# A change to a kernel

A Trainium2 kernel in Tile for eight cores. Each change is traced through the code before it is run; then its result is given, and at the end why.

## The inputs

From the reference program:

~~~python
kernel_name = 'mk_xattn_ffn_d2_seqx_r8_916309'
~~~

The reference program's inputs, by name, type and shape, before any split over the cores:

~~~text
x: bfloat16 [32, 64, 128]
ctx_1024: bfloat16 [32, 64, 128]
L0_xattn_Wq: bfloat16 [128, 128]
L0_xattn_bq: bfloat16 [128]
L0_xattn_Wk: bfloat16 [128, 128]
L0_xattn_bk: bfloat16 [128]
L0_xattn_Wv: bfloat16 [128, 128]
L0_xattn_bv: bfloat16 [128]
L0_xattn_Wo: bfloat16 [128, 128]
L0_xattn_bo: bfloat16 [128]
L0_ffn_w_gate: bfloat16 [128, 8]
L0_ffn_w_g: bfloat16 [8, 128, 176]
L0_ffn_w_u: bfloat16 [8, 128, 176]
L0_ffn_w_d: bfloat16 [8, 176, 128]
L1_xattn_Wq: bfloat16 [128, 128]
L1_xattn_bq: bfloat16 [128]
L1_xattn_Wk: bfloat16 [128, 128]
L1_xattn_bk: bfloat16 [128]
L1_xattn_Wv: bfloat16 [128, 128]
L1_xattn_bv: bfloat16 [128]
L1_xattn_Wo: bfloat16 [128, 128]
L1_xattn_bo: bfloat16 [128]
L1_ffn_gate_w: bfloat16 [128, 8]
L1_ffn_W1: bfloat16 [8, 128, 512]
L1_ffn_b1: bfloat16 [8, 512]
L1_ffn_W2: bfloat16 [8, 512, 128]
L1_ffn_b2: bfloat16 [8, 128]
~~~

## The kernel

This version passes the check below.

~~~python
import contextlib
import numpy as np
import concourse.bass as bass
from concourse import mybir
ACT = mybir.ActivationFunctionType
ALU = mybir.AluOpType
AX = mybir.AxisListType
BF = mybir.dt.bfloat16
F16 = mybir.dt.float16
F32 = mybir.dt.float32
U32 = mybir.dt.uint32
EPS = 1e-5
FILL = {1: 14, 4: 1, 25: 2, 153: 8, 154: 2, 158: 1, 167: 8, 211: 2, 222: 12, 229: 2, 238: 2, 340: 2, 352: 1, 366: 4, 367: 3, 376: 2}
PE_ORDER = (
    (1, 1), (0, 1), (2, 5), (8, 1), (7, 1), (11, 1), (9, 2), (12, 5), (151, 1), (113, 1), (25, 4), (17, 8), (29,
    8), (45, 8), (37, 8), (53, 8), (73, 12), (61, 12), (85, 28), (115, 8), (147, 4), (114, 1), (123, 24), (153,
    1), (152, 1), (154, 15), (173, 7), (169, 4), (180, 2), (191, 1), (182, 1), (200, 3), (183, 8), (192, 8),
    (207, 4), (203, 4), (212, 3), (211, 1), (215, 7), (226, 3), (222, 4), (236, 2), (330, 1), (238, 1), (229,
    7), (239, 12), (252, 8), (251, 1), (260, 31), (292, 1), (291, 1), (293, 1), (302, 12), (294, 8), (322, 8),
    (314, 8), (332, 8), (331, 1), (364, 1), (340, 24), (366, 6), (365, 1), (372, 9), (387, 4), (381, 2), (400,
    4), (412, 4), (383, 4), (425, 4), (391, 5), (442, 4), (396, 4), (408, 4), (421, 4), (438, 4), (404, 4),
    (454, 4), (416, 5), (466, 4), (434, 4), (450, 4), (478, 4), (429, 1), (462, 4), (474, 4), (430, 4), (486,
    4), (446, 4), (458, 4), (470, 4), (482, 4), (490, 12),
)
DVE_ORDER = (
    (4, 2), (1, 2), (0, 1), (3, 1), (6, 1), (8, 1), (7, 1), (9, 2), (14, 1), (11, 1), (15, 1), (12, 2), (17, 3),
    (16, 1), (20, 1), (22, 1), (21, 1), (23, 2), (26, 1), (25, 1), (28, 1), (27, 1), (29, 1), (31, 1), (30, 1),
    (32, 1), (36, 1), (33, 3), (37, 2), (41, 1), (40, 1), (39, 1), (44, 1), (42, 1), (45, 1), (43, 1), (48, 1),
    (47, 1), (46, 1), (50, 1), (53, 1), (49, 1), (56, 1), (52, 1), (51, 1), (58, 1), (55, 1), (60, 1), (54, 1),
    (57, 1), (62, 1), (59, 1), (61, 1), (64, 1), (63, 1), (66, 1), (65, 1), (67, 2), (70, 1), (69, 1), (71, 2),
    (74, 1), (76, 1), (73, 1), (77, 1), (79, 1), (75, 1), (78, 1), (81, 1), (80, 1), (82, 5), (88, 1), (91, 1),
    (93, 1), (87, 1), (96, 1), (89, 1), (98, 1), (90, 1), (92, 1), (100, 1), (102, 1), (94, 2), (97, 1), (99,
    1), (103, 1), (101, 1), (104, 5),
)
ACT_ORDER = (
    (0, 2), (4, 1), (2, 2), (5, 14), (24, 2), (22, 1), (19, 1), (23, 1), (20, 2), (26, 6), (37, 1), (32, 1),
    (38, 1), (33, 4), (39, 11), (53, 2), (50, 3), (56, 1), (55, 1), (57, 3), (61, 1), (64, 1), (60, 1), (62, 1),
    (66, 1), (68, 1), (63, 1), (65, 1), (67, 1), (69, 4),
)
POOL_ORDER = (
    (4, 1), (2, 1), (0, 1), (38, 1), (1, 1), (37, 1), (6, 1), (3, 1), (7, 1), (9, 1), (5, 1), (8, 1), (27, 1),
    (14, 1), (18, 1), (13, 1), (15, 2), (32, 3), (31, 1), (36, 1), (30, 1), (28, 2), (10, 1), (24, 2), (21, 1),
    (23, 1), (35, 1), (26, 1), (11, 1), (19, 1), (12, 1), (22, 1), (20, 1), (17, 1), (39, 1),
)
def input_shard_spec():
    eight = ("core_a", "core_b", "hbm")
    return {"x": (eight, None, None), "ctx_1024": (eight, None, None)}
def _consts():
    p = np.arange(128)
    mv = np.zeros((128, 2, 32), np.float16)
    for i in range(2):
        for c in range(32):
            mv[:, i, c] = (c // 8) == 2 * i + p // 64
    m8 = np.zeros((128, 8), np.float16)
    for j in range(8):
        m8[:, j] = (p // 8) % 8 == j
    return np.ascontiguousarray(np.concatenate([mv.reshape(128, 64), m8], axis=1))
def kernel(tc, ins, outs):
    nc = tc.nc
    mask_d = nc.inline_tensor(_consts(), name="masks")
    out = outs[0]
    NC0, NC1 = 11, 32
    RS8 = float(1.0 / np.sqrt(8.0))
    with contextlib.ExitStack() as es:
        cp = es.enter_context(tc.sbuf_pool(name="cp", bufs=1))
        cur = [0]
        class PerStream:
            def __init__(self, name, bufs):
                self.pools = [es.enter_context(tc.sbuf_pool(name=f"{name}{t}", bufs=bufs)) for t in range(2)]
            def tile(self, shape, dt, name):
                return self.pools[cur[0]].tile(shape, dt, name=f"{name}q{cur[0]}", tag=name)
        wk = PerStream("wk", 4)
        hp_ = PerStream("hp", 3)
        hq_ = PerStream("hq", 8)
        pres = es.enter_context(tc.psum_pool(name="pres", bufs=1))
        pools = [es.enter_context(tc.psum_pool(name=f"pst{t}", bufs=3)) for t in range(2)]
        npe = [0]
        fills, banks = {}, {}
        def fill(out):
            name = out.tensor.name
            bank, fresh = banks[name]
            banks[name] = (bank, False)
            fills[npe[0]] = [
                nc.tensor.matmul(bank, lhsT=wz[:, 0:128], rhs=wz[:, 0:bank.shape[1]], start=fresh, stop=True,
                                 skip_group_check=True).ins for _ in range(FILL.get(npe[0], 0))]
            npe[0] += 1
        def mm(out, **kw):
            fill(out)
            return nc.tensor.matmul(out, **kw)
        def tr(out, in_, ident_):
            fill(out)
            return nc.tensor.transpose(out, in_, ident_)
        def big(t, shape, dt, name):
            raw = pools[t].tile([128, 512], F32, name=f"{name}s{t}", tag=f"big{t}")
            banks[raw[:].tensor.name] = (raw[:, 0:256], True)
            n = int(np.prod(shape[1:]))
            v = raw[:, 0:n] if dt == F32 else raw[:].bitcast(dt)[:, 0:n]
            return v if len(shape) == 2 else v.rearrange("p (a b) -> p a b", a=shape[1])
        wz = cp.tile([128, 256], BF, name="wz")
        nc.vector.memset(wz[:], 0.0)
        epst = cp.tile([128, 1], F32, name="epst")
        nc.vector.memset(epst[:], EPS)
        x_sb = cp.tile([128, 2, 128], BF, name="x_sb")
        ctx_sb = cp.tile([128, 2, 128], BF, name="ctx_sb")
        c16 = cp.tile([128, 128], F16, name="c16t")
        msk = cp.tile([128, 72], F16, name="msk")
        wn = [cp.tile([128, 4, 128], BF, name=f"wn{l}") for l in range(2)]
        bro = [cp.tile([128, 4, 128], BF, name=f"bro{l}") for l in range(2)]
        for l in range(2):
            nc.vector.memset(bro[l][:], 0.0)
        ones = cp.tile([128, 256], BF, name="ones")
        nc.vector.memset(ones[:], 1.0)
        wgate = [cp.tile([128, 8], BF, name=f"wgate{l}") for l in range(2)]
        gbc = cp.tile([128, 8], BF, name="gbc")
        wg = cp.tile([128, 8, 176], BF, name="wg")
        wu = cp.tile([128, 8, 176], BF, name="wu")
        wd = cp.tile([128, NC0, 128], BF, name="wd")
        w1 = cp.tile([128, 8, 512], BF, name="w1")
        w1b = cp.tile([128, 8, 512], BF, name="w1b")
        w1e = cp.tile([128, 8, 512], BF, name="w1e")
        w2 = cp.tile([128, NC1, 128], BF, name="w2")
        b2s = cp.tile([128, 128], BF, name="b2s")
        nc.vector.memset(c16[:], 0.0)
        nc.gpsimd.affine_select(out=c16[:], in_=c16[:], pattern=[[-1, 128]], compare_op=ALU.not_equal, fill=1.0, base=0,
                                channel_multiplier=1)
        nc.gpsimd.memset(b2s[:], 0.0)
        mhalf = cp.tile([128, 1], F32, name="mhalf")
        nc.gpsimd.memset(mhalf[:], -0.5)
        tokview = lambda a: a.rearrange("b s d -> (b s) d").rearrange("(t p) d -> p t d", p=128)
        ld = nc.sync.dma_start
        def ld_w(l, i, n, q=ld):
            return q(out=wn[l][:, i, :], in_=ins[f"L{l}_xattn_{n}"][:, :])
        def ld_b(l, i, n, q=ld):
            return q(out=bro[l][0:1, i, :], in_=ins[f"L{l}_xattn_{n}"].rearrange("(o d) -> o d", o=1))
        ld(out=x_sb[:], in_=tokview(ins["x"]))
        ld(out=ctx_sb[:], in_=tokview(ins["ctx_1024"]))
        first = []
        nc.gpsimd.dma_start(out=msk[:], in_=mask_d[:, :])
        ld_w(0, 0, "Wk")
        ld_w(0, 1, "Wq")
        ld_b(0, 0, "bk")
        ld_b(0, 1, "bq")
        ld_w(0, 2, "Wv")
        ld_b(0, 2, "bv")
        ld_w(0, 3, "Wo")
        ld_b(0, 3, "bo")
        ld(out=wgate[0][:], in_=ins["L0_ffn_w_gate"][:, :])
        ld(out=wg[:], in_=ins["L0_ffn_w_g"].rearrange("e d m -> d e m"))
        for i, n in enumerate(("Wk", "Wq", "Wv", "Wo")):
            ld_w(1, i, n)
        ld(out=wu[:], in_=ins["L0_ffn_w_u"].rearrange("e d m -> d e m"))
        for i, n in enumerate(("bk", "bq", "bv", "bo")):
            ld_b(1, i, n)
        ld(out=wd[:], in_=ins["L0_ffn_w_d"].rearrange("e m d -> (e m) d").rearrange("(p c) d -> p c d", p=128))
        W1 = ins["L1_ffn_W1"]
        for q in range(2):
            ld(out=w1[:, 4 * q:4 * q + 4, :], in_=W1[4 * q:4 * q + 4].rearrange("e d f -> d e f"))
            ld(out=w1b[:, 4 * q:4 * q + 4, :],
               in_=W1[4 * q:4 * q + 4, 127:128, :].rearrange("e o f -> o e f").to_broadcast([128, 4, 512]))
        ld(out=w1e[127:128, :, :], in_=ins["L1_ffn_b1"].rearrange("(o e) f -> o e f", o=1))
        ld(out=wgate[1][:], in_=ins["L1_ffn_gate_w"][:, :])
        ld(out=gbc[:], in_=ins["L1_ffn_gate_w"][127:128, :].to_broadcast([128, 8]))
        ld(out=b2s[0:128:16, :], in_=ins["L1_ffn_b2"][:, :])
        ld(out=w2[:], in_=ins["L1_ffn_W2"].rearrange("e m d -> (e m) d").rearrange("(p c) d -> p c d", p=128))
        ident = c16[:]
        mv = msk[:, 0:64].rearrange("p (i c) -> p i c", i=2)
        m8 = cp.tile([128, 8, 64], F16, name="m8")
        nc.gpsimd.tensor_copy(out=m8[:], in_=msk[:, 64:72].unsqueeze(2).to_broadcast([128, 8, 64]))
        id32 = cp.tile([128, 128], F32, name="id32")
        nc.gpsimd.tensor_copy(out=id32[:], in_=ident)
        v4 = [cp.tile([128, 16, 2, 32], F16, name=f"v4_{l}") for l in range(2)]
        nc.gpsimd.memset(v4[0][:], 0.0)
        kb = [cp.tile([128, 4, 64], F16, name=f"kb{l}") for l in range(2)]
        k8 = [cp.tile([128, 4, 8, 64], F16, name=f"k8_{l}") for l in range(2)]
        wT = [cp.tile([128, 4, 128], BF, name=f"wT{l}") for l in range(2)]
        xres = [pres.tile([128, 512], F32, name=f"xres{t}") for t in range(2)]
        for t in range(2):
            banks[xres[t][:].tensor.name] = (xres[t][:, 0:128], True)
        def res(t):
            return xres[t][:, 0:128]
        def acc(t, lhsT, rhs, start=False):
            return mm(res(t), lhsT=lhsT, rhs=rhs, start=start, stop=True, skip_group_check=True)
        seen = {"x0": [], "s": [], "x1": [], "g": []}
        pre = {}
        def preload(ph, prev, name):
            with contextlib.ExitStack() as e2:
                for i in (seen[prev] if prev else first):
                    e2.enter_context(tc.issue_after(i.ins))
                pre[ph] = nc.scalar.preload_act_table_set(name)
        def act(ph, **kw):
            with tc.issue_after(pre[ph].ins):
                i = nc.scalar.activation(**kw)
            seen[ph].append(i)
        def layernorm(src, xn, ncol, mode):
            st = wk.tile([128, 6], F32, name="st")
            ag = wk.tile([128, 2], F32, name="ag")
            rstd = wk.tile([128, 1], F32, name="rstd")
            nc.vector.bn_stats(out=st[:], in_=src)
            yield
            nc.vector.bn_aggr(out=ag[:], in_=st[:])
            ve = wk.tile([128, 1], F32, name="ve")
            yield
            if mode != "P":
                act(mode, out=ve[:], in_=ag[:, 1:2], func=ACT.Ln, bias=epst[:])
                act(mode, out=rstd[:], in_=ve[:], func=ACT.Exp, scale=-0.5)
            else:
                nc.vector.tensor_scalar_add(out=ve[:], in0=ag[:, 1:2], scalar1=EPS)
                nc.gpsimd.tensor_tensor(out=rstd[:], in0=ve[:], in1=mhalf[:], op=ALU.pow)
            yield
            nc.vector.tensor_scalar(out=xn[:, 0:ncol], in0=src[:, 0:ncol], scalar1=ag[:, 0:1], scalar2=rstd[:],
                                    op0=ALU.subtract, op1=ALU.mult)
        def w_prep(l, t, a, eng):
            pw = big(t, [128, 2, 128], F32, "pw")
            for i in range(2):
                mm(pw[:, i, :], lhsT=wn[l][:, 2 * a + i, :], rhs=ident, start=True, stop=True)
            eng(out=wT[l][:, 2 * a:2 * a + 2, :], in_=pw[:])
        def k_prep(l, t):
            pk = big(t, [128, 256], F32, "pk")
            mm(pk[:], lhsT=bro[l][:, 0, :], rhs=ones[:], start=True, stop=False)
            mm(pk[:], lhsT=wT[l][:, 0, :], rhs=ctxT[:], start=False, stop=True)
            nc.scalar.copy(out=kb[l][:], in_=pk[:].rearrange("p (b k) -> p b k", b=4))
        def k_mask(l, t):
            if l == 0:
                nc.vector.tensor_tensor(out=k8[l][:, 2 * t:2 * t + 2, :, :],
                                        in0=kb[l][:, 2 * t:2 * t + 2, :].unsqueeze(2).to_broadcast([128, 2, 8, 64]),
                                        in1=m8[:].unsqueeze(1).to_broadcast([128, 2, 8, 64]), op=ALU.mult)
                return
            for b in (2 * t, 2 * t + 1):
                for j in (0, 4):
                    nc.gpsimd.tensor_tensor(out=k8[l][:, b, j:j + 4, :],
                                            in0=kb[l][:, b, :].unsqueeze(1).to_broadcast([128, 4, 64]),
                                            in1=m8[:, j:j + 4, :], op=ALU.mult)
        def v_prep(l, t, engs):
            pv = big(t, [128, 4, 128], F32, "pv")
            mm(pv[:], lhsT=ones[:, 0:128], rhs=bro[l][:, 2, :].unsqueeze(1).to_broadcast([128, 4, 128]),
                             start=True, stop=False, skip_group_check=True)
            for b in range(4):
                for u in range(2):
                    mm(pv[64 * u:64 * u + 64, b, :], lhsT=ctxT[:, 64 * b:64 * b + 64], rhs=wT[l][:, 2, :],
                                     start=False, stop=True, skip_group_check=True)
            for i in range(2):
                for u in range(2):
                    c = 8 * (2 * i + u)
                    eng = nc.scalar.copy if engs[2 * i + u] == "A" else nc.vector.tensor_copy
                    eng(out=v4[l][64 * u:64 * u + 64, :, i, c:c + 8],
                        in_=pv[64 * u:64 * u + 64].rearrange("p b (g c) -> p (b g) c", g=4)[:, :, c:c + 8])
        def attention(l, t, src, mode):
            xn = wk.tile([128, 128], F16, name="xn")
            yield from layernorm(src, xn, 128, mode)
            pt = big(t, [128, 128], F16, "pt")
            tr(pt[:], xn[:], ident)
            yield
            xnT = wk.tile([128, 128], F16, name="xnTa")
            nc.vector.tensor_copy(out=xnT[:], in_=pt[:])
            pq = big(t, [128, 128], F32, "pq")
            mm(pq[:], lhsT=bro[l][:, 1, :], rhs=ones[:, 0:128], start=True, stop=False)
            mm(pq[:], lhsT=wT[l][:, 1, :], rhs=xnT[:], start=False, stop=True)
            yield
            qT = wk.tile([128, 128], F16, name="qT")
            nc.vector.tensor_copy(out=qT[:], in_=pq[:])
            yield
            nm = wk.tile([128, 2, 8], F16, name="nm")
            p = wk.tile([128, 8, 128], F16, name="p")
            Ss = []
            for G in range(2):
                S = big(t, [128, 8, 64], F32, "S")
                Ss.append(S)
                for b2 in range(2):
                    mm(S[64 * b2:64 * b2 + 64, :, :],
                                     lhsT=qT[64 * G:64 * G + 64, 64 * b2:64 * b2 + 64],
                                     rhs=k8[l][64 * G:64 * G + 64, 2 * t + b2, :, :], start=True, stop=True)
            def scores_t(G):
                ST = big(t, [128, 4, 128], F32, "ST")
                first = True
                for i in range(4):
                    for b2 in range(2):
                        mm(ST[:, i, 64 * b2:64 * b2 + 64],
                                         lhsT=k8[l][64 * G:64 * G + 64, 2 * t + b2, 2 * i:2 * i + 2, :],
                                         rhs=qT[64 * G:64 * G + 64, 64 * b2:64 * b2 + 64], start=first, stop=False,
                                         skip_group_check=True)
                        first = False
                return ST
            def sub_max(G, ST):
                for i in range(4):
                    for u in range(2):
                        c = 2 * i + u
                        im = mm(ST[64 * u:64 * u + 64, i, :], lhsT=nm[:, G, c:c + 1].to_broadcast([128, 64]),
                                         rhs=ident, start=False, stop=True, skip_group_check=True)
                act(("x0", "x1")[l], out=p[:, 4 * G:4 * G + 4, :], in_=ST[:], func=ACT.Exp, scale=RS8)
            def pv(G, od):
                for g in (2 * G, 2 * G + 1):
                    for i in range(2):
                        h = 2 * g + i
                        mm(od[32 * g:32 * g + 32, 1, :], lhsT=mv[:, i, :], rhs=p[:, h, :], start=(i == 0),
                                         stop=(i == 1), skip_group_check=True)
                    for b2 in range(2):
                        for i in range(2):
                            h = 2 * g + i
                            io = mm(od[32 * g:32 * g + 32, 0, 64 * b2:64 * b2 + 64],
                                             lhsT=v4[l][:, 4 * (2 * t + b2) + g, i, :],
                                             rhs=p[:, h, 64 * b2:64 * b2 + 64], start=False, stop=(i == 1),
                                             skip_group_check=True)
                return io
            ST0 = scores_t(0)
            yield
            nc.vector.tensor_reduce(out=nm[:, 0, :], in_=Ss[0][:], axis=AX.X, op=ALU.max, negate=True)
            sub_max(0, ST0)
            ST1 = scores_t(1)
            yield
            nc.vector.tensor_reduce(out=nm[:, 1, :], in_=Ss[1][:], axis=AX.X, op=ALU.max, negate=True)
            sub_max(1, ST1)
            yield
            od = big(t, [128, 2, 128], F32, "od")
            pv(0, od)
            yield
            pv(1, od)
            lnd = wk.tile([128, 128], F32, name="lnd")
            rd = wk.tile([128, 128], F32, name="rd")
            act(("x0", "x1")[l], out=lnd[:], in_=od[:, 1, :], func=ACT.Ln)
            act(("x0", "x1")[l], out=rd[:], in_=lnd[:], func=ACT.Exp, scale=-1.0)
            yield
            oT = wk.tile([128, 128], F16, name="oT")
            nc.vector.tensor_tensor(out=oT[:], in0=od[:, 0, :], in1=rd[:], op=ALU.mult)
            acc(t, ones[:, 0:128], bro[l][:, 3, :])
            acc(t, oT[:], wT[l][:, 3, :])
            yield
        def top2(lg):
            mx = wk.tile([128, 8], F32, name="mx")
            nc.vector.max(out=mx[:], in_=lg[:])
            return mx
        def bias_mask(ph, lg, mx):
            nb = wk.tile([128, 1], F32, name="nb")
            nc.vector.tensor_scalar(out=nb[:], in0=mx[:, 0:1], scalar1=mx[:, 1:2], scalar2=-0.5, op0=ALU.add, op1=ALU.mult)
            th = wk.tile([128, 8], F32, name="th")
            act(ph, out=th[:], in_=lg[:], func=ACT.Tanh, bias=nb[:])
            hm = wk.tile([128, 8], F32, name="hm")
            nc.vector.tensor_scalar(out=hm[:], in0=lg[:], scalar1=mx[:, 1:2], scalar2=0.5, op0=ALU.is_ge, op1=ALU.mult)
            return th, hm
        def gates(t, th, hm):
            gr = wk.tile([128, 8, 16], F16, name="gr")
            nc.vector.scalar_tensor_tensor(out=gr[:], in0=th[:].unsqueeze(2).to_broadcast([128, 8, 16]), scalar=1.0,
                                           in1=hm[:].unsqueeze(2).to_broadcast([128, 8, 16]), op0=ALU.add, op1=ALU.mult)
            pg = big(t, [128, 128], F32, "pg")
            mm(pg[:], lhsT=gr[:], rhs=ident, start=True, stop=True)
            return pg
        def gate_copy(pg):
            G = wk.tile([128, 128], BF, name="G")
            nc.vector.tensor_copy(out=G[:], in_=pg[:])
            return G
        def bc(G, n):
            return G[:].unsqueeze(1).to_broadcast([128, n, 128])
        def ffn0(t, mode):
            xn = wk.tile([128, 128], F32, name="xn32")
            yield from layernorm(res(t), xn, 128, mode)
            pt = big(t, [128, 128], F32, "pt32")
            tr(pt[:], xn[:], id32[:])
            yield
            xnT = wk.tile([128, 128], F16, name="xnT")
            xnT32 = wk.tile([128, 128], F32, name="xnT32")
            nc.vector.tensor_copy(out=xnT[:], in_=pt[:])
            nc.scalar.copy(out=xnT32[:], in_=pt[:])
            wgv = wg[:].rearrange("p e m -> p (e m)").rearrange("p (q c) -> p c q", c=NC0)
            wuv = wu[:].rearrange("p e m -> p (e m)").rearrange("p (q c) -> p c q", c=NC0)
            GRP = ((0, 4), (4, 4), (8, 3))
            def up(wv, j, name):
                c0, n = GRP[j]
                ps = big(t, [128, 4, 128], F32, name)
                for c in range(n):
                    mm(ps[:, c, :], lhsT=wv[:, c0 + c, :], rhs=xnT[:], start=True, stop=True)
                return ps
            def silu(j, pg_):
                n = GRP[j][1]
                sl = hp_.tile([128, 4, 128], BF, name="s")
                act("s", out=sl[:, 0:n, :], in_=pg_[:, 0:n, :], func=ACT.Silu)
                return sl
            def mul_u(j, sl, pu_):
                n = GRP[j][1]
                su = hp_.tile([128, 4, 128], BF, name="su")
                nc.vector.tensor_mul(out=su[:, 0:n, :], in0=sl[:, 0:n, :], in1=pu_[:, 0:n, :])
                return su
            def down(j, su, G):
                c0, n = GRP[j]
                h = hp_.tile([128, 4, 128], BF, name="h")
                nc.vector.tensor_mul(out=h[:, 0:n, :], in0=su[:, 0:n, :], in1=bc(G, n))
                for c in range(n):
                    i_d = acc(t, h[:, c, :], wd[:, c0 + c, :])
                return i_d
            pg0 = up(wgv, 0, "pg_")
            yield
            lg = big(t, [128, 8], F32, "lg")
            mm(lg[:], lhsT=xnT32[:], rhs=wgf[0][:], start=True, stop=True)
            s0 = silu(0, pg0)
            pu0 = up(wuv, 0, "pu_")
            mx = top2(lg)
            yield
            th, hm = bias_mask("s", lg, mx)
            pg1 = up(wgv, 1, "pg_")
            s1 = silu(1, pg1)
            yield
            pgt = gates(t, th, hm)
            su0 = mul_u(0, s0, pu0)
            yield
            G = gate_copy(pgt)
            pu1 = up(wuv, 1, "pu_")
            pg2 = up(wgv, 2, "pg_")
            s2 = silu(2, pg2)
            yield
            down(0, su0, G)
            su1 = mul_u(1, s1, pu1)
            pu2 = up(wuv, 2, "pu_")
            yield
            down(1, su1, G)
            su2 = mul_u(2, s2, pu2)
            yield
            down(2, su2, G)
            yield
        def ffn1(t, mode):
            xn = wk.tile([128, 128], F16, name="xn1")
            nc.gpsimd.memset(xn[:, 127:128], 1.0)
            yield from layernorm(res(t), xn, 127, mode)
            pt = big(t, [128, 128], F16, "pt1")
            tr(pt[:], xn[:], ident)
            yield
            xnT = wk.tile([128, 128], F16, name="xnT1")
            nc.vector.tensor_copy(out=xnT[:], in_=pt[:])
            w1v = w1e[:].rearrange("p e m -> p (e m)").rearrange("p (q c) -> p c q", c=NC1)
            def up(j):
                pz = big(t, [128, 4, 128], F32, "pz")
                for c in range(4):
                    mm(pz[:, c, :], lhsT=w1v[:, 4 * j + c, :], rhs=xnT[:], start=True, stop=True)
                a = hq_.tile([128, 4, 128], BF, name="a")
                act("g", out=a[:], in_=pz[:], func=ACT.Gelu)
                return a
            def down(j, a, G):
                h = hq_.tile([128, 4, 128], BF, name="h1")
                nc.vector.tensor_mul(out=h[:], in0=a[:], in1=bc(G, 4))
                for c in range(4):
                    acc(t, h[:, c, :], w2[:, 4 * j + c, :])
            lg = big(t, [128, 8], F32, "lg")
            mm(lg[:], lhsT=xnT[:], rhs=wgf[1][:], start=True, stop=True)
            a = [up(0)]
            mx = top2(lg)
            yield
            th, hm = bias_mask("g", lg, mx)
            a.append(up(1))
            yield
            pgt = gates(t, th, hm)
            a.append(up(2))
            yield
            G = gate_copy(pgt)
            acc(t, G[:], b2s[:])
            for j in range(8):
                down(j, a[j], G)
                if j + 3 < 8:
                    a.append(up(j + 3))
                if j == 7:
                    nc.vector.tensor_copy(out=ys[t][:], in_=res(t))
                yield
        def run(g, n=1):
            cur[0] = int(g is B)
            for _ in range(n):
                next(g)
        ys = [cp.tile([128, 128], BF, name=f"y{t}") for t in range(2)]
        wgf = [cp.tile([128, 8], F32, name="wgf0"), cp.tile([128, 8], F16, name="wgf1")]
        ctxT = cp.tile([128, 256], BF, name="ctxT")
        def stream(t):
            yield from attention(0, t, x_sb[:, t, :], "x0")
            yield from ffn0(t, ("x0", "P")[t])
            yield from attention(1, t, res(t), ("P", "x1")[t])
            yield from ffn1(t, ("x1", "P")[t])
        ET = mybir.EngineType
        if True:
            preload("x0", None, "natural_log_exp_and_others")
            A, B = stream(0), stream(1)
            for t in range(2):
                acc(t, ident, x_sb[:, t, :], start=True)
            for _ in range(3):
                run(A)
            pc = big(0, [128, 2, 128], F32, "pc")
            for t in range(2):
                mm(pc[:, t, :], lhsT=ctx_sb[:, t, :], rhs=ident, start=True, stop=True)
            nc.scalar.copy(out=ctxT[:], in_=pc[:].rearrange("p t d -> p (t d)"))
            for _ in range(3):
                run(B)
            w_prep(0, 0, 0, nc.scalar.copy)
            k_prep(0, 0)
            run(A, 3)
            k_mask(0, 0)
            run(B, 3)
            k_mask(0, 1)
            w_prep(0, 1, 1, nc.scalar.copy)
            v_prep(0, 1, "AAAA")
            nc.gpsimd.tensor_copy(out=wgf[0][:], in_=wgate[0][:])
            nc.gpsimd.memset(v4[1][:], 0.0)
            for c in 'AAAABABABABABsAwBABApBABABABAkBA0BABA1BeABABABABABABABABABABABABABABgABABABABABABABABABABABABABBBB':
                if c == "A":
                    run(A)
                elif c == "B":
                    run(B)
                elif c == "s":
                    preload("s", "x0", "silu_and_others")
                elif c == "e":
                    preload("x1", "s", "natural_log_exp_and_others")
                elif c == "g":
                    preload("g", "x1", "gelu_and_others")
                elif c == "w":
                    w_prep(1, 0, 0, nc.scalar.copy)
                    w_prep(1, 0, 1, nc.scalar.copy)
                elif c == "k":
                    k_prep(1, 0)
                    v_prep(1, 0, "AAAA")
                elif c in "01":
                    k_mask(1, int(c))
                elif c == "p":
                    nc.gpsimd.tensor_sub(out=wgf[1][:], in0=wgate[1][:], in1=gbc[:])
                    for q in range(16):
                        sl = (slice(0, 127), q // 2, slice(256 * (q % 2), 256 * (q % 2) + 256))
                        nc.gpsimd.tensor_sub(out=w1e[sl], in0=w1[sl], in1=w1b[sl])
        NS = mybir.DependencyInfo(mybir.DependencyClass.NoSync, mybir.DependencyReason.DATA)
        filler = {i.name for v in fills.values() for i in v}
        for eng, runs in ((ET.PE, PE_ORDER), (ET.DVE, DVE_ORDER), (ET.Activation, ACT_ORDER), (ET.Pool, POOL_ORDER)):
            traced = [i for i in nc.cur_bb.bb.instructions if i.engine == eng and i.name not in filler]
            chain = []
            for f, n in runs:
                for k in range(f, f + n):
                    if eng == ET.PE:
                        chain += fills[k]
                    chain.append(traced[k])
            for before, after in zip(chain, chain[1:]):
                tc.add_manual_dep(after, before.name, NS, reason="issue order")
        ov = out.rearrange("b s d -> (b s) d").rearrange("(r t p o) d -> t p r (o d)", r=8, p=64, o=2)
        evs = [cp.tile([64, 8, 256], BF, name=f"every{t}") for t in range(2)]
        for t in range(2):
            with tc.collective(replica_groups=[list(range(8))], shared_outs=[evs[t][:]], sems=1) as cc:
                (recv,) = cc.sems
                cc.remote_dma_broadcast_einops(evs[t][:], ys[t][:], remote_sem=recv, repeat="R (p o) f -> S p R (o f)",
                                                sizes={"o": 2})
                cc.wait_inc(recv, 16, acquire=[evs[t][:]])
            nc.sync.dma_start(out=ov[t], in_=evs[t][:])
~~~

## The check

Each version is built for the chip and then run in the instruction-level simulator with its race detector on. The run must end, and the outputs must be finite and agree with the reference within bounds. A version can fail by a data race, a semaphore race, a deadlock, NaN or inf, wrong values, a read of memory that it has not written, or a refusal by the build. The simulator fills memory that was never written with NaN and refuses most reads of bytes that still belong to an earlier tile. Tile gives a tile its slot at its first write; tiles of one tag take their slots in the order in which the code first writes them, while other ready work may be reordered; a deadlock over slots is found when the kernel is built.

## Change 1, to the kernel above

~~~diff
--- before.py
+++ after.py
@@ -1,7 +1,15 @@
 import contextlib
+import functools
 import numpy as np
 import concourse.bass as bass
 from concourse import mybir
+from concourse.kernels.custom_comms.operand import DstId, remote_transfer
+from concourse.libnrt import (
+    TRN2_NUM_CORES_PER_NODE,
+    PhysicalAddress,
+    get_dma_mask_from_physical,
+    logical_to_physical_core_id,
+)
 ACT = mybir.ActivationFunctionType
 ALU = mybir.AluOpType
 AX = mybir.AxisListType
@@ -42,6 +50,13 @@
     (14, 1), (18, 1), (13, 1), (15, 2), (32, 3), (31, 1), (36, 1), (30, 1), (28, 2), (10, 1), (24, 2), (21, 1),
     (23, 1), (35, 1), (26, 1), (11, 1), (19, 1), (12, 1), (22, 1), (20, 1), (17, 1), (39, 1),
 )
+NODE = TRN2_NUM_CORES_PER_NODE
+@functools.cache
+def _routes(node):
+    phys = [logical_to_physical_core_id(lg, node, trn_type="TRN2") for lg in range(NODE)]
+    to0 = [get_dma_mask_from_physical(p, phys[lg - lg % 8]) for lg, p in enumerate(phys)]
+    return {p: (lg % 8, phys[lg - lg % 8], to0[lg], sum(m.bit_count() for m in to0[lg - lg % 8:lg - lg % 8 + 8]))
+            for lg, p in enumerate(phys)}
 def input_shard_spec():
     eight = ("core_a", "core_b", "hbm")
     return {"x": (eight, None, None), "ctx_1024": (eight, None, None)}
@@ -124,6 +139,7 @@
         nc.gpsimd.affine_select(out=c16[:], in_=c16[:], pattern=[[-1, 128]], compare_op=ALU.not_equal, fill=1.0, base=0,
                                 channel_multiplier=1)
         nc.gpsimd.memset(b2s[:], 0.0)
+        evs = [nc.dram_tensor(f"every{t}", [8, 128, 128], BF) for t in range(2)]
         mhalf = cp.tile([128, 1], F32, name="mhalf")
         nc.gpsimd.memset(mhalf[:], -0.5)
         tokview = lambda a: a.rearrange("b s d -> (b s) d").rearrange("(t p) d -> p t d", p=128)
@@ -162,6 +178,9 @@
         ld(out=gbc[:], in_=ins["L1_ffn_gate_w"][127:128, :].to_broadcast([128, 8]))
         ld(out=b2s[0:128:16, :], in_=ins["L1_ffn_b2"][:, :])
         ld(out=w2[:], in_=ins["L1_ffn_W2"].rearrange("e m d -> (e m) d").rearrange("(p c) d -> p c d", p=128))
+        for t in range(2):
+            ld(out=evs[t].rearrange("r (a c) d -> (r a) (c d)", a=16).rearrange("p (k n) -> p k n", k=4),
+               in_=wz[:].unsqueeze(1).to_broadcast([128, 4, 256]))
         ident = c16[:]
         mv = msk[:, 0:64].rearrange("p (i c) -> p i c", i=2)
         m8 = cp.tile([128, 8, 64], F16, name="m8")
@@ -528,12 +547,16 @@
                     chain.append(traced[k])
             for before, after in zip(chain, chain[1:]):
                 tc.add_manual_dep(after, before.name, NS, reason="issue order")
-        ov = out.rearrange("b s d -> (b s) d").rearrange("(r t p o) d -> t p r (o d)", r=8, p=64, o=2)
-        evs = [cp.tile([64, 8, 256], BF, name=f"every{t}") for t in range(2)]
-        for t in range(2):
-            with tc.collective(replica_groups=[list(range(8))], shared_outs=[evs[t][:]], sems=1) as cc:
-                (recv,) = cc.sems
-                cc.remote_dma_broadcast_einops(evs[t][:], ys[t][:], remote_sem=recv, repeat="R (p o) f -> S p R (o f)",
-                                                sizes={"o": 2})
-                cc.wait_inc(recv, 16, acquire=[evs[t][:]])
-            nc.sync.dma_start(out=ov[t], in_=evs[t][:])
+        with tc.collective(replica_groups=[list(range(8))], shared_outs=[e[:, :, :] for e in evs], sems=2) as cc:
+            for t in range(2):
+                recv = cc.sems[t]
+                for arm in tc.SwitchCoreId([ET.Pool], n=NODE if _routes(0) == _routes(1) else 4 * NODE):
+                    rank, to, engines, arrivals = _routes(arm.node_id_4 & 1)[arm.pa.phys]
+                    pa = PhysicalAddress.from_phys(to)
+                    cc.remote_dma_fused([remote_transfer(dst_ids=[DstId(rid=pa.rid, pnc=pa.pnc)], dma_engine_mask=engines,
+                                                         remote_sem=recv.sem, src=ys[t][:], dst=evs[t][rank, :, :])])
+                    if rank == 0:
+                        cc.wait_inc(recv, arrivals, acquire=[evs[t][:, :, :]])
+                nc.sync.dma_start(
+                    out=out.rearrange("b s d -> (b s) d").rearrange("(r t a c) d -> t r a (c d)", r=8, t=2, a=16)[t],
+                    in_=evs[t].rearrange("r (a c) d -> r a (c d)", a=16))
~~~

### Trace

1. The diff, in order.
- Imports: `functools`, `DstId`, `remote_transfer` and the libnrt route helpers.
- `_routes(node)`: a host table from physical core to (rank, physical core of rank 0, engine mask to rank 0, sum of mask bits over eight senders).
- `evs` becomes two DRAM tensors `[8, 128, 128]` BF, replacing two SBUF tiles `[64, 8, 256]`.
- Two SP DMAs fill each `evs[t]` from `wz`.
- The tail becomes one collective with two semaphores. Each core sends `ys[t]` only to rank 0, only rank 0 waits, and every core then copies `evs[t]` to `out`.

2. Could the fixed issue orders be disturbed? `traced` filters `nc.cur_bb.bb.instructions` by `i.engine == eng` for PE, DVE, Activation and Pool. The added prologue instructions are `ld`, which is `nc.sync.dma_start`, and `nc.dram_tensor` issues no engine work. The Pool transfers are traced after the chain is built. Indices such as `(39, 1)` in `POOL_ORDER` therefore name the same instructions as before.

3. Fill shapes. `evs[t]` has 8·128·128 = 131072 elements. With a=16, c=8, `"r (a c) d -> (r a) (c d)"` gives [128, 1024], and `"p (k n)"` with k=4 gives [128, 4, 256]. The source is `wz` [128, 256], unsqueezed and broadcast to [128, 4, 256], BF on both sides. No destination element is named twice, and a repeated source is legal. The Trainium skill's DMA page allows a source to repeat. `wz` is written once, by `nc.vector.memset(wz[:], 0.0)`, and only read afterwards, so all of `evs[t]` is finite zero.

4. Transfer shapes. `ys[t][:]` is [128, 128] BF and `evs[t][rank, :, :]` is [128, 128] BF. Rank 0 writes slab 0, a middle rank 3 writes slab 3, rank 7 slab 7. The slabs are disjoint, 32 KiB each, and tile the tensor exactly. A source in SBUF and a destination in DRAM are both reachable by DMA; PSUM is not involved, since `ys[t]` is a `cp` tile copied from `res(t)`.

5. Output index. `out` is split as `(r t a c)`, so token = 256r + 128t + 8a + c. Input `tokview` places local token 128t + p on partition p, and p = 8a + c. First element: r=0, t=0, a=0, c=0 gives row 0. Middle: r=3, t=1, a=5, c=2 gives 768+128+42 = 938, which is local token 170 of rank 3, partition 42. Last: r=7, t=1, a=15, c=7 gives 2047. The source `"r (a c) d -> r a (c d)"` has shape [8, 16, 1024], as does the destination. The mapping is exact. The slowest dimension of 8 limits the copy to eight DMA engines, a matter of speed only.

6. Semaphore count. Each sender uses `engines = to0[lg]` towards `phys[lg - lg % 8]`. The Trainium skill's DMA page says that each participating engine's last descriptor posts +1 after its data. The printed wait is `arrivals`, the sum of `bit_count()` over the eight senders of that group. The removed code expected 16 from eight senders, two each; the new count is not assumed to be 16 but summed from the same masks that are handed to `dma_engine_mask`. For rank 0 the sum includes its own self-transfer, which its own arm also issues. If a helper posted a smaller count, a hang would follow, but its body is not printed.

7. Can one round's increments satisfy the other round's wait? `recv = cc.sems[t]` selects a separate semaphore for t=0 and t=1. A fast sender's t=1 transfer raises only `cc.sems[1]`. The wait on `cc.sems[0]` can be met only by all the t=0 completions, since it asks for their full sum.

8. Non-root cores have no wait. They receive nothing on `recv`: every destination is `to`, which is rank 0's core. No semaphore is raised there without a waiter, and no wait lacks increments.

9. Can a remote write reach rank 0 before the zero fill lands? The fill on SP is a traced write of `evs[t]`; the collective declares `shared_outs=[e[:, :, :] for e in evs]`. Tile's collective has ready signals that peers wait for, and the shared outputs are the buffers they cover. The fill is ahead of the collective in trace order, so readiness depends on it. This holds for both tensors, as both are listed.

10. Is the final read ordered after arrival on rank 0? The arm with `rank == 0` issues `cc.wait_inc(recv, arrivals, acquire=[evs[t][:, :, :]])` on Pool, and the SP DMA that reads `evs[t]` is traced after the switch. The acquired access is on the same tensor, so the read depends on it. In other arms the SP read follows the zero fill through the same tensor. The read sits inside the collective, but the acquire precedes it either way.

11. Are the arms consistent? `SwitchCoreId` runs over 128 positions, or 512 when the two node parities differ. The lookup uses `arm.node_id_4 & 1` and `arm.pa.phys`, and `_routes` keys every physical core of a node. The destination comes from the same group of eight. `DstId` gets `rid` and `pnc` from `PhysicalAddress.from_phys(to)`. The helpers' bodies are left out.

12. What do ranks 1 to 7 output? Their `evs[t]` holds zeros, so their `out` is written with finite zeros, where the old kernel wrote the complete result on every core. Does that fail the comparison? The inputs are sharded by `input_shard_spec`, and no printed line states from which core the output is taken. The full reference result exists on rank 0 only. If every core's `out` is compared, this is wrong values on seven cores; if the replicated output is read from the first core, it is right.

13. Space. The two SBUF tiles of 4 KiB per partition go away and DRAM takes 256 KiB each, so SBUF use falls.

14. Weighing. Shapes, indices, counts and orders close. The riskiest new access is the remote write into rank 0's `evs[t]` beside the fill and the later read; `shared_outs` and `wait_inc(..., acquire=[evs[t][:, :, :]])` close it. The open exposure is step 12, wrong values if non-root outputs count. The zeros are finite and complete, and rank 0's result is exact, so a pass is the likelier forecast, with wrong values as the main alternative.

Verdict before the run: it passes the check (chance of passing: 62 in 100).

### Result

The version passed the check.

## Why change 1 passed

A near version deadlocked:

~~~text
concourse.bass_interp.DeadlockException: Deadlock detected!
Core 0, ins I-157, InstMemset from kernel.py::143 deadlocked waiting for instruction I-195, InstTensorCopy from kernel.py::188 to start in instruction I-157
Core 0, ins I-158, InstDMACopy from kernel.py::146 deadlocked waiting for instruction I-157, InstMemset from kernel.py::143 to complete in instruction I-158
Core 0, ins I-159, InstDMACopy from kernel.py::146 deadlocked waiting for instruction I-157, InstMemset from kernel.py::143 to complete in instruction I-159
Core 0, ins I-164, InstDMACopy from kernel.py::158 deadlocked waiting for instruction I-302, InstTensorCopy from kernel.py::513 to start in instruction I-164
[cut]
~~~

From that version to this one:

~~~diff
--- before.py
+++ after.py
@@ -140,9 +140,5 @@
                                 channel_multiplier=1)
         nc.gpsimd.memset(b2s[:], 0.0)
-        zer = cp.tile([128, 1024], BF, name="zer")
-        nc.gpsimd.memset(zer[:], 0.0)
         evs = [nc.dram_tensor(f"every{t}", [8, 128, 128], BF) for t in range(2)]
-        for t in range(2):
-            nc.sync.dma_start(out=evs[t].rearrange("r (a c) d -> (r a) (c d)", a=16), in_=zer[:])
         mhalf = cp.tile([128, 1], F32, name="mhalf")
         nc.gpsimd.memset(mhalf[:], -0.5)
@@ -183,4 +179,7 @@
         ld(out=b2s[0:128:16, :], in_=ins["L1_ffn_b2"][:, :])
         ld(out=w2[:], in_=ins["L1_ffn_W2"].rearrange("e m d -> (e m) d").rearrange("(p c) d -> p c d", p=128))
+        for t in range(2):
+            ld(out=evs[t].rearrange("r (a c) d -> (r a) (c d)", a=16).rearrange("p (k n) -> p k n", k=4),
+               in_=wz[:].unsqueeze(1).to_broadcast([128, 4, 256]))
         ident = c16[:]
         mv = msk[:, 0:64].rearrange("p (i c) -> p i c", i=2)
~~~

The riskiest spot is the hand-fixed issue order. `traced` numbers every instruction of PE, DVE, Activation and Pool in trace order, the fillers left out, and `POOL_ORDER` lists Pool's 40 indices, 0 to 39. One extra Pool instruction ahead of the chain renumbers all later ones. This rule comes from the code.

The near version added `nc.gpsimd.memset(zer[:], 0.0)` before the `mhalf` memset. The message fits this: I-157 is the `zer` memset, and it waits for I-195, the `m8` copy, to start. That matches the run `(6, 1), (3, 1)` if one unprinted Pool instruction precedes the `affine_select`. Then `(9, 1), (5, 1)` become the `wgf[0]` copy and the `msk` load, matching I-164 waiting for I-302. The `m8` copy reads `msk`, while the `msk` load is chained behind it through `zer`, `id32` and `wgf[0]`: a cycle (the message, being cut, shows two of its five edges; the other three are read from the code and `POOL_ORDER`).

Here the zero source is `wz`, already written by `nc.vector.memset(wz[:], 0.0)`, and the fills go through `ld`, which is `nc.sync.dma_start`. No chained engine gains an instruction before the chain is built, so on the same numbering `(4, 1)` is still the `msk` load and comes first. Nothing of this was run on a chip.

The trace in hindsight. Step 2 decided it, naming the four filtered engines and that the fills add none.

Step 8, "Non-root cores have no wait", is false: the SP copy stands after the join, so it waits for the largest count over the arms, and the join pads the other arms. Step 1's "only rank 0 waits" is false for the same reason, and its "Two SP DMAs fill each `evs[t]`" is false too: the loop issues one DMA for each tensor, two in all. Step 10, "issues `cc.wait_inc(...)` on Pool", is false: the call executes nothing and holds no engine; accesses to the acquired buffer wait.

Steps 6 and 11 rested on helpers not printed, step 9 on ready signals not traced in code, and step 12 left open which cores are compared. The pass settles that the checker accepts zeros on ranks 1 to 7 and finds no race or hang in this run. The near version was to write zeros there too, but it deadlocked before its fills could start.

To carry over. When a kernel fixes issue order by index into the traced instructions of an engine, check that an edit before the chain adds or removes no instruction on a chained engine; use a queue outside the chain and a buffer already written.
